# A change to a kernel

A Trainium2 kernel in raw Bass. Each change is traced through the code before it is run; then its result is given, and at the end why.

## The inputs

From the reference program:

~~~python
kernel_name = 'mk_adj_resnorm_d2_adj_64_5a3f1b'
~~~

The reference program's inputs, by name, type and shape:

~~~text
x: float32 [8, 3000, 64]
adj: float32 [8, 3000, 3000]
L0_gnn_kernel: float32 [4, 64, 16]
L0_gnn_attention_kernel: float32 [4, 64, 16]
L0_gnn_attention_kernel_2: float32 [4, 64, 16]
L0_gnn_bias: float32 [1, 1, 4, 16]
L1_gnn_Wm0: float32 [64, 64]
L1_gnn_Ws0: float32 [64, 64]
L1_gnn_b0: float32 [64]
L1_gnn_Wm1: float32 [64, 64]
L1_gnn_Ws1: float32 [64, 64]
L1_gnn_b1: float32 [64]
L1_gnn_Wm2: float32 [64, 64]
L1_gnn_Ws2: float32 [64, 64]
L1_gnn_b2: float32 [64]
~~~

## The kernel

This version passes the check below.

~~~python
from contextlib import ExitStack
import concourse.bass as bass
from concourse import mybir
F32 = mybir.dt.float32
BF16 = mybir.dt.bfloat16
FP8 = mybir.dt.float8e4
U8 = mybir.dt.uint8
ALU = mybir.AluOpType
ACT = mybir.ActivationFunctionType
AX = mybir.AxisListType
B, N, F = 8, 3000, 64
H, D = 4, 16
HD = H * D
P = 125
T = N // P
CT = 4
C = CT * P
NC = N // C
PIECE = 2 * C
NJ = N // PIECE
BPP = PIECE // P
LAYERS = 3
PAIRS = H // 2
KS = 6 * D
KX = KS + 2
V = D + 1
UNITS = CT * NJ * H
assert UNITS == T * PAIRS
PIECES = CT * NJ
LAG = 3
BIG = 2.0 ** 35
ONE8 = 56.0
EPS = 1e-5
NEG = -3.0e38
PART_S = (0, 0, 1, 1, 0, 2)
PART_O = (0, 1, 0, 1, 2, 0)
def region_plan():
    plan = [(4 * p + 1, "mask", p) for p in range(PIECES)]
    plan += [(12 * t + 14, "shift", t) for t in range(CT)]
    return sorted(plan)
PLAN = region_plan()
MISC_A, MISC_B = len(PLAN), 1
MISC_GRAPH = NC * (MISC_A + MISC_B)
TURN_OF = {(kind, i): n for n, (_, kind, i) in enumerate(PLAN)}
def build(nc, x, adj, kernel, att1, att2, bias, wm, ws, bb, out):
    scratch = nc.dram_tensor("scratch", (3, 2 * HD, N), BF16, kind="Internal").ap()
    with ExitStack() as ctx:
        def sb(name, shape, dt):
            return ctx.enter_context(nc.sbuf_tensor(name, shape, dt))
        def psum(name, shape, dt):
            return ctx.enter_context(nc.psum_tensor(name, shape, dt))
        def sem(name):
            return ctx.enter_context(nc.semaphore(name))
        AT = sb("AT", [P, T, N], U8)
        MT = sb("MT", [P, 2, T, C], BF16)
        FO = sb("FO", [KX, H, N], BF16)
        FS = sb("FS", [KS, 3, H, C], BF16)
        FQ = sb("FQ", [KX, 2, H, C], BF16)
        A32 = sb("A32", [P, 2, PIECE], F32)
        M16 = sb("M16", [P, 3, PIECE], BF16)
        E = sb("E", [128, 4, PIECE], F32)
        VA = sb("VA", [P, T, H, V], F32)
        OT = sb("OT", [128, C], F32)
        ON = sb("ON", [P, CT, H, V], F32)
        H0 = sb("H0", [P, T, HD], F32)
        ident = sb("ident", [128, 128], F32)
        ident16 = sb("ident16", [128, 128], BF16)
        cm = sb("cm", [P, H, NJ], F32)
        mx = sb("mx", [P, H], F32)
        sh = sb("sh", [P, H], F32)
        sh2 = sb("sh2", [P, H], F32)
        shift = sb("shift", [P, H, 2], BF16)
        den = sb("den", [P, CT, H], F32)
        rden = sb("rden", [P, CT, H], F32)
        wqk = sb("wqk", [F, 2 * HD], F32)
        wv = sb("wv", [F, HD], F32)
        biasb = sb("biasb", [P, HD], F32)
        HT = sb("HT", [F + 1, N], F32)
        W3 = sb("W3", [F + 1, LAYERS, 2 * F], F32)
        floor = sb("floor", [P, LAYERS], F32)
        mean = sb("mean", [P, T], F32)
        var = sb("var", [P, T], F32)
        std = sb("std", [P, T], F32)
        rstd = sb("rstd", [P, T], F32)
        work = MT[:, :, :, :].rearrange("p a t c -> p (a t c)").bitcast(F32)
        TF = T * F
        X = work[:, 0:TF].rearrange("p (t f) -> p t f", f=F)
        HC = work[:, TF:2 * TF].rearrange("p (t f) -> p t f", f=F)
        SELF = work[:, 2 * TF:3 * TF].rearrange("p (t f) -> p t f", f=F)
        TMP = work[:, 3 * TF:4 * TF].rearrange("p (t f) -> p t f", f=F)
        M3 = work[:, 4 * TF:4 * TF + T * 3 * F // 2].bitcast(BF16).rearrange("p (t c) -> p t c", c=3 * F)
        assert 4 * TF + T * 3 * F // 2 <= T * C
        free = E[:, :, :].rearrange("p s c -> p (s c)")
        xin = free[0:P, 0:2 * CT * F].rearrange("p (s t f) -> p s t f", s=2, f=F)
        at = 2 * CT * F
        xT = free[0:F, at:at + 2 * C].rearrange("p (s c) -> p s c", s=2)
        at += 2 * C
        rest = free[:, at:at + C]
        at += C
        parts = free[:, at:at + 3 * C].bitcast(BF16).rearrange("p (s a c) -> p s a c", s=2, a=3)
        assert at + 3 * C <= 4 * PIECE and 2 * HD == 128
        pA = psum("pA", [128, 2, 512], F32)
        pB = psum("pB", [128, 2, 2, 512], F32)
        pO = psum("pO", [128, 512], F32)
        misc = psum("misc", [128, 512], F32)
        misc16 = misc[:, :].bitcast(BF16).rearrange("p (b c) -> p b c", c=128)
        pAcc = pB[:, :, :, :].rearrange("p a b c -> p (a b) c")
        w_loaded = sem("w_loaded")
        consts = sem("consts")
        ident_step = sem("ident_step")
        w_turned = sem("w_turned")
        w_placed = sem("w_placed")
        x_in = [sem("x_in0"), sem("x_in1")]
        x_turned = sem("x_turned")
        x_sb = sem("x_sb")
        proj_full = sem("proj_full")
        val_full = sem("val_full")
        high_done = sem("high_done")
        val_done = sem("val_done")
        rest_done = sem("rest_done")
        mid_done = sem("mid_done")
        parts_done = sem("parts_done")
        scr_out = [sem("scr_out0"), sem("scr_out1")]
        fo_in = sem("fo_in")
        fs_in = sem("fs_in")
        a_in = [sem("a_in0"), sem("a_in1")]
        m16_ready = sem("m16_ready")
        fq_ready = sem("fq_ready")
        sn_full = sem("sn_full")
        max_done = sem("max_done")
        stat = sem("stat")
        shift_done = sem("shift_done")
        misc_full = sem("misc_full")
        misc_done = sem("misc_done")
        at_done = sem("at_done")
        sm_full = sem("sm_full")
        relu_done = sem("relu_done")
        sx_full = sem("sx_full")
        exp_done = sem("exp_done")
        pv_done = sem("pv_done")
        ot_done = sem("ot_done")
        fin = sem("fin")
        x_res = sem("x_res")
        ln = sem("ln")
        std_done = sem("std_done")
        x1_done = sem("x1_done")
        hc_ready = sem("hc_ready")
        ht_full = sem("ht_full")
        ht_done = sem("ht_done")
        wx_full = sem("wx_full")
        self_done = sem("self_done")
        m3_step = sem("m3_step")
        m3_done = sem("m3_done")
        acc_full = sem("acc_full")
        acc_done = sem("acc_done")
        add_done = sem("add_done")
        y_done = sem("y_done")
        y_out = sem("y_out")
        passed = sem("passed")
        x_v = x.rearrange("b (t p) f -> b p t f", p=P)
        out_v = out.rearrange("b (t p) f -> b p t f", p=P)
        adj_v = adj.rearrange("b (t p) (j c) -> b t j p c", p=P, c=PIECE)
        scr_v = scratch.rearrange("a p n -> p a n")
        id_p = ident[0:P, 0:P]
        id16 = ident16[0:P, 0:P]
        def banks(ap):
            return ap.rearrange("p (a c) -> p a c", a=2)
        def chunks(b, k):
            return b * NC + k
        def turns(b, k):
            if isinstance(k, int) and k == 0:
                return b * MISC_GRAPH
            return b * MISC_GRAPH + k * (MISC_A + MISC_B) - MISC_B
        N_CONST = 7
        def apart(eng):
            eng.sem_inc(passed, 1)
        block = ctx.enter_context(nc.Block())
        @block.sync
        def _(sp):
            for dst, src in ((wqk[:, 0:HD], att1), (wqk[:, HD:2 * HD], att2), (wv[:, :], kernel)):
                sp.dma_start(dst.rearrange("f (h d) -> f h d", h=H), src.rearrange("h f d -> f h d")
                             ).then_inc(w_loaded, 16)
            sp.dma_start(biasb[:, :], bias.rearrange("a b h d -> (a b h d)").partition_broadcast(P)
                         ).then_inc(w_loaded, 16)
            for l in range(LAYERS):
                sp.dma_start(SELF[0:F, l, :], ws[l]).then_inc(w_loaded, 16)
                sp.dma_start(TMP[0:F, l, :], wm[l]).then_inc(w_loaded, 16)
            sp.wait_ge(consts, N_CONST)
            for l in range(LAYERS):
                sp.dma_start(W3[F:F + 1, l, 0:F], bb[l].unsqueeze(0)).then_inc(w_loaded, 16)
            def load_x(b, c):
                if c >= 2:
                    sp.wait_ge(x_turned, chunks(b, c) - 1)
                    apart(sp)
                sp.dma_start(xin[:, c % 2, :, :], x_v[b, :, CT * c:CT * c + CT, :]
                             ).then_inc(x_in[c % 2], 16)
            def load_queries(k, slot):
                for g in range(6):
                    sp.dma_start(FS[D * g:D * g + D, slot, :, :],
                                 scratch[PART_S[g], 0:HD, bass.ds(k * C, C)].rearrange(
                                     "(h d) n -> d h n", h=H)).then_inc(fs_in, 16)
            def load_rows(b, k):
                for p in range(PIECES):
                    sp.wait_ge(m16_ready, chunks(b, k) * PIECES + p + 1)
                    apart(sp)
                    sp.dma_start(A32[:, p % 2, :], adj_v[b, k * CT + p // NJ, p % NJ]
                                 ).then_inc(a_in[p % 2], 16)
            with sp.Fori(0, B) as b:
                sp.wait_ge(y_done, b + 1)
                apart(sp)
                load_x(b, 0)
                load_x(b, 1)
                for c in range(NC):
                    sp.wait_ge(parts_done, chunks(b, c) + 1)
                    apart(sp)
                    sp.dma_start(scr_v[:, :, C * c:C * c + C], parts[:, c % 2, :, :]
                                 ).then_inc(scr_out[c % 2], 16)
                    if c + 2 < NC:
                        load_x(b, c + 2)
                for s in scr_out:
                    sp.wait_ge(s, (b + 1) * (16 * NC // 2))
                apart(sp)
                for g in range(6):
                    sp.dma_start(FO[D * g:D * g + D, :, :],
                                 scratch[PART_O[g], HD:2 * HD, :].rearrange("(h d) n -> d h n", h=H)
                                 ).then_inc(fo_in, 16)
                load_queries(0, 0)
                load_rows(b, 0)
                load_queries(1, 1)
                with sp.Fori(1, NC - 1) as k:
                    load_rows(b, k)
                    load_queries(k + 1, (k + 1) % 3)
                load_rows(b, NC - 1)
                sp.wait_ge(relu_done, (b + 1) * (NC * UNITS))
                apart(sp)
                sp.wait_ge(at_done, (b + 1) * T)
                apart(sp)
                sp.dma_start(X, x_v[b]).then_inc(x_res, 16)
                sp.wait_ge(y_done, b + 2)
                apart(sp)
                sp.dma_start(out_v[b], HC).then_inc(y_out, 16)
                sp.wait_ge(y_out, (b + 1) * 16)
                apart(sp)
        @block.tensor
        def _(pe):
            mm = nc.tensor.matmul
            pe.wait_ge(ident_step, 3)
            pe.wait_ge(w_loaded, 16 * (4 + 3 * LAYERS))
            for l in range(LAYERS):
                for o, w in ((0, SELF), (F, TMP)):
                    last = nc.tensor.transpose(pA[0:F, 0, 2 * F * l + o:2 * F * l + o + F], w[0:F, l, :],
                                               ident[0:F, 0:F])
            last.then_inc(w_turned, 1)
            pe.wait_ge(w_placed, 1)
            def prologue(b):
                for c in range(NC + 1):
                    if c < NC:
                        pe.wait_ge(x_in[c % 2], (b * (NC // 2) + c // 2 + 1) * 16)
                        if c >= 2:
                            pe.wait_ge(x_sb, chunks(b, c) - 1)
                        apart(pe)
                        for t in range(CT):
                            last = nc.tensor.transpose(pA[0:F, c % 2, P * t:P * t + P], xin[:, c % 2, t, :],
                                                       id_p)
                        last.then_inc(x_turned, 1)
                    if c >= 1:
                        d = c - 1
                        pe.wait_ge(x_sb, chunks(b, d) + 1)
                        if d >= 2:
                            pe.wait_ge(rest_done, chunks(b, d) - 1)
                            pe.wait_ge(val_done, chunks(b, d) - 1)
                        mm(pB[:, 0, d % 2, 0:C], wqk[:, :], xT[:, d % 2, :], start=True, stop=True
                           ).then_inc(proj_full, 1)
                        for t in range(CT):
                            last = mm(pB[0:P, 1, d % 2, F * t:F * t + F], xT[:, d % 2, P * t:P * t + P],
                                      wv[:, :], start=True, stop=True)
                        last.then_inc(val_full, 1)
            def scores_a(b, k, u):
                t, j, h = u // (NJ * H), u // H % NJ, u % H
                if u == 0:
                    pe.wait_ge(fs_in, (chunks(b, k) + 1) * 96)
                pe.wait_ge(max_done, chunks(b, k) * UNITS + u + 1)
                for a in range(2):
                    last = mm(pA[0:P, a, 0:C], FS[:, k % 3, h, P * t:P * t + P],
                              FO[0:KS, h, PIECE * j + C * a:PIECE * j + C * a + C], start=True, stop=True)
                last.then_inc(sn_full, 1)
            def turn(b, k, kind, i):
                n = turns(b, k) + TURN_OF[kind, i]
                pe.wait_ge(misc_done, n + 1)
                if kind == "mask":
                    pe.wait_ge(m16_ready, chunks(b, k) * PIECES + i + 3)
                    for s in range(BPP):
                        last = nc.tensor.transpose(misc16[0:P, s, 0:P], M16[:, i % 3, P * s:P * s + P], id16)
                else:
                    pe.wait_ge(shift_done, chunks(b, k) * CT + i + 1)
                    for h in range(H):
                        last = nc.tensor.transpose(misc16[KS:KX, h, 0:P], shift[:, h, :], id16)
                last.then_inc(misc_full, 1)
            def scores_b(b, k, u):
                i, pair = u // PAIRS, u % PAIRS
                pe.wait_ge(exp_done, chunks(b, k) * UNITS + u + 1)
                for a in range(2):
                    h = 2 * pair + a
                    last = mm(pB[0:P, u % 2, a, 0:C], FO[0:KS, h, P * i:P * i + P], FS[:, k % 3, h, :],
                              start=True, stop=True)
                last.then_inc(sm_full, 1)
            def exponent_b(b, k, u):
                i, pair = u // PAIRS, u % PAIRS
                if u == 0:
                    pe.wait_ge(fq_ready, chunks(b, k) + 1)
                    pe.wait_ge(misc_done, turns(b, k + 1) + 1)
                pe.wait_ge(relu_done, chunks(b, k) * UNITS + u + 1)
                for a in range(2):
                    h = 2 * pair + a
                    last = mm(pB[0:P, u % 2, a, 0:C], FO[0:KX, h, P * i:P * i + P], FQ[:, k % 2, h, :],
                              start=False, stop=True, skip_group_check=True)
                last.then_inc(sx_full, 1)
            def values_b(b, k, i):
                pe.wait_ge(exp_done, chunks(b, k) * UNITS + 2 * i + 4)
                for h in range(H):
                    last = mm(pO[32 * h:32 * h + V, 0:C], VA[:, i, h, :],
                              E[0:P, (2 * i + h // 2) % 4, C * (h % 2):C * (h % 2) + C],
                              start=(i == 0), stop=(i == T - 1))
                last.then_inc(pv_done, 1)
            def region(b, k, a, bb_):
                lag = LAG if a and bb_ else 0
                plan = list(PLAN) if a else []
                for s in range(UNITS + (4 if bb_ else 0)):
                    if bb_ and s < UNITS:
                        scores_b(b, k - 1, s)
                    if a and 0 <= s - lag < UNITS:
                        scores_a(b, k, s - lag)
                    if bb_ and 1 <= s <= UNITS:
                        exponent_b(b, k - 1, s - 1)
                    if bb_ and s >= 4 and s % 2 == 0:
                        values_b(b, k - 1, (s - 4) // 2)
                    while plan and plan[0][0] == s - lag:
                        turn(b, k, *plan.pop(0)[1:])
                for _, kind, i in plan:
                    turn(b, k, kind, i)
                if bb_:
                    pe.wait_ge(ot_done, (chunks(b, k - 1) + 1) * H)
                    n = turns(b, k) + (MISC_A if a else 0)
                    pe.wait_ge(misc_done, n + 1)
                    apart(pe)
                    for t in range(CT):
                        last = nc.tensor.transpose(misc[0:P, 128 * t:128 * t + 128], OT[:, P * t:P * t + P],
                                                   ident[:, :])
                    last.then_inc(misc_full, 1)
            wx = (pO, misc)
            def layer(b, l):
                n = b * LAYERS + l
                pe.wait_ge(hc_ready, b * (LAYERS + 1) + l + 1)
                for g in range(NC + 1):
                    if g < NC:
                        if g >= 2:
                            pe.wait_ge(ht_done, n * NC + g - 1)
                        apart(pe)
                        for t in range(CT):
                            last = nc.tensor.transpose(pA[0:F, g % 2, P * t:P * t + P], HC[:, CT * g + t, :],
                                                       id_p)
                        last.then_inc(ht_full, 1)
                    if g >= 1:
                        d = g - 1
                        pe.wait_ge(ht_done, n * NC + d + 1)
                        if d >= 2:
                            pe.wait_ge(m3_done, n * NC + d - 1)
                            pe.wait_ge(self_done, n * NC + d - 1)
                        for t in range(CT):
                            q = C * d + P * t
                            last = mm(wx[d % 2][0:P, 2 * F * t:2 * F * t + 2 * F], HT[:, q:q + P],
                                      W3[:, l, :], start=True, stop=True)
                        last.then_inc(wx_full, 1)
                pe.wait_ge(m3_done, (n + 1) * NC)
                apart(pe)
                for t in range(T):
                    if t % 2 == 0 and t >= 8:
                        pe.wait_ge(acc_done, n * (T // 2) + t // 2 - 3)
                        apart(pe)
                    for i in range(T):
                        last = mm(pAcc[0:P, t // 2 % 4, 3 * F * (t % 2):3 * F * (t % 2) + 3 * F],
                                  AT[:, i, P * t:P * t + P].bitcast(FP8), M3[:, i, :],
                                  start=(i == 0), stop=(i == T - 1))
                    if t % 2:
                        last.then_inc(acc_full, 1)
            with pe.Fori(0, B) as b:
                prologue(b)
                pe.wait_ge(fo_in, (b + 1) * 96)
                region(b, 0, True, False)
                with pe.Fori(1, NC) as k:
                    region(b, k, True, True)
                region(b, NC, False, True)
                with pe.Fori(0, LAYERS) as l:
                    layer(b, l)
        @block.vector
        def _(dve):
            v = nc.vector
            v.memset(FO[KS:KX, :, :], 1.0).then_inc(consts, 1)
            v.memset(VA[:, :, :, :], 1.0).then_inc(consts, 1)
            v.memset(OT[:, :], 0.0).then_inc(consts, 1)
            v.memset(W3[:, :, :], 0.0).then_inc(consts, 1)
            v.memset(HT[F:F + 1, :], 1.0).then_inc(consts, 1)
            v.memset(floor[:, 0:LAYERS - 1], 0.0).then_inc(consts, 1)
            v.memset(floor[:, LAYERS - 1:LAYERS], NEG).then_inc(consts, 1)
            dve.sem_inc(max_done, 1)
            dve.sem_inc(y_done, 1)
            dve.sem_inc(exp_done, 2)
            dve.sem_inc(misc_done, 1)
            dve.sem_inc(m16_ready, 2)
            dve.wait_ge(consts, N_CONST)
            def prologue(b):
                for c in range(NC):
                    n = chunks(b, c) + 1
                    dve.wait_ge(high_done, n)
                    if c >= 1:
                        dve.wait_ge(parts_done, n - 1)
                    v.tensor_tensor(rest, pB[:, 0, c % 2, 0:C], parts[:, c % 2, 0, :], ALU.subtract
                                    ).then_inc(rest_done, 1)
                    dve.wait_ge(rest_done, n)
                    v.tensor_copy(parts[:, c % 2, 1, :], rest).then_inc(mid_done, 1)
                    dve.wait_ge(mid_done, n)
                    v.tensor_tensor(parts[:, c % 2, 2, :], rest, parts[:, c % 2, 1, :], ALU.subtract
                                    ).then_inc(parts_done, 1)
            def maximum_a(b, k, u):
                p, h = u // H, u % H
                if h == 0:
                    dve.wait_ge(m16_ready, chunks(b, k) * PIECES + p + 3)
                dve.wait_ge(sn_full, chunks(b, k) * UNITS + u + 1)
                apart(dve)
                v.tensor_tensor_reduce(pA[0:P, :, 0:C], pA[0:P, :, 0:C], banks(M16[:, p % 3, :]), 1.0, NEG,
                                       ALU.add, ALU.max, cm[:, h, p % NJ:p % NJ + 1]).then_inc(max_done, 1)
            def shifts_a(b, k, t):
                n = (chunks(b, k) * CT + t) * 4
                dve.wait_ge(max_done, chunks(b, k) * UNITS + (t + 1) * NJ * H + 1)
                v.tensor_reduce(mx[:, :], cm[:, :, :], AX.X, ALU.max).then_inc(stat, 1)
                dve.wait_ge(stat, n + 1)
                v.tensor_scalar(sh2[:, :], mx[:, :], -1.25, None, ALU.mult).then_inc(stat, 1)
                dve.wait_ge(stat, n + 2)
                v.scalar_tensor_tensor(out=sh[:, :], in0=mx[:, :], scalar=-0.25, op0=ALU.mult,
                                       in1=sh2[:, :], op1=ALU.min).then_inc(stat, 1)
                dve.wait_ge(stat, n + 3)
                v.tensor_copy(shift[:, :, 0], sh[:, :]).then_inc(stat, 1)
                dve.wait_ge(stat, n + 4)
                v.tensor_tensor(shift[:, :, 1], sh[:, :], shift[:, :, 0], ALU.subtract
                                ).then_inc(shift_done, 1)
            def relu_b(b, k, u):
                if u == 0:
                    dve.wait_ge(misc_done, turns(b, k + 1) + 1)
                dve.wait_ge(sm_full, chunks(b, k) * UNITS + u + 1)
                i = u // PAIRS
                v.scalar_tensor_tensor(out=pB[0:P, u % 2, :, 0:C], in0=pB[0:P, u % 2, :, 0:C], scalar=0.0,
                                       op0=ALU.max, in1=MT[:, k % 2, i, :].unsqueeze(1).broadcast_to([P, 2, C]),
                                       op1=ALU.add).then_inc(relu_done, 1)
            def finish_b(b, k, n):
                f = chunks(b, k) * 5
                h0 = H0[:, bass.ds(k * CT, CT), :]
                h04 = h0.rearrange("p t (h d) -> p t h d", h=H)
                dve.wait_ge(misc_done, n + 2)
                v.tensor_scalar(den[:, :, :], ON[:, :, :, D], 1e-30, None, ALU.max).then_inc(fin, 1)
                dve.wait_ge(fin, f + 1)
                v.reciprocal(rden[:, :, :], den[:, :, :]).then_inc(fin, 1)
                dve.wait_ge(fin, f + 2)
                v.tensor_tensor(h04, ON[:, :, :, 0:D], rden[:, :, :].unsqueeze(3).broadcast_to([P, CT, H, D]),
                                ALU.mult).then_inc(fin, 1)
                dve.wait_ge(fin, f + 3)
                v.tensor_tensor(h0, h0, biasb[:, :].unsqueeze(1).broadcast_to([P, CT, HD]), ALU.add
                                ).then_inc(fin, 1)
                dve.wait_ge(fin, f + 4)
                v.tensor_scalar(h0, h0, 0.0, None, ALU.max).then_inc(fin, 1)
            def region(b, k, a, bb_):
                lag = LAG if a and bb_ else 0
                for s in range(UNITS + lag):
                    if a and 0 <= s - lag < UNITS:
                        maximum_a(b, k, s - lag)
                        if (s - lag + 1) % (NJ * H) == 0:
                            shifts_a(b, k, (s - lag) // (NJ * H))
                    if bb_ and s < UNITS:
                        relu_b(b, k - 1, s)
                if bb_:
                    finish_b(b, k - 1, turns(b, k) + (MISC_A if a else 0))
            def layernorm(n, m, first_in, dst, done):
                def bc(s):
                    return s[:, :].unsqueeze(2).broadcast_to([P, T, F])
                v.tensor_tensor(X, X, first_in, ALU.add).then_inc(ln, 1)
                dve.wait_ge(ln, n + 1)
                v.tensor_reduce(mean[:, :], X, AX.X, ALU.add).then_inc(ln, 1)
                dve.wait_ge(ln, n + 2)
                v.tensor_scalar(mean[:, :], mean[:, :], 1.0 / F, None, ALU.mult).then_inc(ln, 1)
                dve.wait_ge(ln, n + 3)
                v.tensor_tensor(X, X, bc(mean), ALU.subtract).then_inc(ln, 1)
                dve.wait_ge(ln, n + 4)
                v.tensor_tensor(TMP, X, X, ALU.mult).then_inc(ln, 1)
                dve.wait_ge(ln, n + 5)
                v.tensor_reduce(var[:, :], TMP, AX.X, ALU.add).then_inc(ln, 1)
                dve.wait_ge(ln, n + 6)
                v.tensor_scalar(var[:, :], var[:, :], 1.0 / F, EPS, ALU.mult, ALU.add).then_inc(ln, 1)
                dve.wait_ge(std_done, m)
                v.reciprocal(rstd[:, :], std[:, :]).then_inc(ln, 1)
                dve.wait_ge(ln, n + 8)
                v.tensor_tensor(dst, X, bc(rstd), ALU.mult).then_inc(done, 1)
            def layer(b, l):
                n = b * LAYERS + l
                for g in range(NC):
                    q = slice(CT * g, CT * g + CT)
                    wxm = wx[g % 2][0:P, :].rearrange("p (t c) -> p t c", t=CT)[:, :, F:2 * F]
                    dve.wait_ge(self_done, n * NC + g + 1)
                    if g >= 1:
                        dve.wait_ge(m3_done, n * NC + g)
                    v.tensor_tensor(TMP[:, q, :], wxm, M3[:, q, 0:F], ALU.subtract).then_inc(m3_step, 1)
                    dve.wait_ge(m3_step, (n * NC + g) * 2 + 1)
                    v.tensor_copy(M3[:, q, F:2 * F], TMP[:, q, :]).then_inc(m3_step, 1)
                    dve.wait_ge(m3_step, (n * NC + g) * 2 + 2)
                    v.tensor_tensor(M3[:, q, 2 * F:3 * F], TMP[:, q, :], M3[:, q, F:2 * F], ALU.subtract
                                    ).then_inc(m3_done, 1)
                for q in range(T // 2):
                    m = n * (T // 2) + q + 1
                    dve.wait_ge(acc_full, m)
                    v.tensor_reduce(TMP[:, 2 * q:2 * q + 2, :],
                                    pAcc[0:P, q % 4, 0:6 * F].rearrange("p (t a f) -> p t f a", t=2, a=3),
                                    AX.X, ALU.add).then_inc(acc_done, 1)
                    dve.wait_ge(acc_done, m)
                    v.tensor_tensor(HC[:, 2 * q:2 * q + 2, :], TMP[:, 2 * q:2 * q + 2, :],
                                    SELF[:, 2 * q:2 * q + 2, :], ALU.add).then_inc(add_done, 1)
                dve.wait_ge(add_done, (n + 1) * (T // 2))
                v.tensor_scalar(HC, HC, floor[:, bass.ds(l, 1)], None, ALU.max).then_inc(hc_ready, 1)
            wx = (pO, misc)
            with dve.Fori(0, B) as b:
                prologue(b)
                region(b, 0, True, False)
                with dve.Fori(1, NC) as k:
                    region(b, k, True, True)
                region(b, NC, False, True)
                dve.wait_ge(x_res, (b + 1) * 16)
                dve.wait_ge(fin, (b + 1) * (5 * NC))
                layernorm(b * 16, b * 2 + 1, H0[:, :, :], HC, hc_ready)
                with dve.Fori(0, LAYERS) as l:
                    layer(b, l)
                dve.wait_ge(x1_done, b + 1)
                dve.wait_ge(hc_ready, (b + 1) * (LAYERS + 1))
                layernorm(b * 16 + 8, b * 2 + 2, HC, HC, y_done)
        @block.scalar
        def _(act):
            cp = nc.scalar.copy
            act.wait_ge(consts, N_CONST)
            act.wait_ge(w_turned, 1)
            cp(W3[0:F, :, :], pA[0:F, 0, 0:2 * F * LAYERS].rearrange("p (l c) -> p l c", l=LAYERS)
               ).then_inc(w_placed, 1)
            def prologue(b):
                for c in range(NC + 1):
                    if c < NC:
                        act.wait_ge(x_turned, chunks(b, c) + 1)
                        if c >= 2:
                            act.wait_ge(val_full, chunks(b, c) - 1)
                        cp(xT[:, c % 2, :], pA[0:F, c % 2, 0:C]).then_inc(x_sb, 1)
                    if c >= 1:
                        d = c - 1
                        act.wait_ge(proj_full, chunks(b, d) + 1)
                        if d >= 2:
                            act.wait_ge(scr_out[d % 2], (b * (NC // 2) + d // 2) * 16)
                        cp(parts[:, d % 2, 0, :], pB[:, 0, d % 2, 0:C]).then_inc(high_done, 1)
                        act.wait_ge(val_full, chunks(b, d) + 1)
                        cp(VA[:, CT * d:CT * d + CT, :, 0:D],
                           pB[0:P, 1, d % 2, 0:CT * F].rearrange("p (t h d) -> p t h d", t=CT, h=H)
                           ).then_inc(val_done, 1)
            def empty(b, k, kind, i):
                act.wait_ge(misc_full, turns(b, k) + TURN_OF[kind, i] + 1)
                if kind == "mask":
                    t, j = i // NJ, i % NJ
                    cp(MT[:, k % 2, BPP * j:BPP * j + BPP, P * t:P * t + P], misc16[0:P, :, 0:P]
                       ).then_inc(misc_done, 1)
                else:
                    cp(FQ[KS:KX, k % 2, :, P * i:P * i + P], misc16[KS:KX, 0:H, 0:P]).then_inc(misc_done, 1)
            def exp_b(b, k, u):
                act.wait_ge(sx_full, chunks(b, k) * UNITS + u + 1)
                if u >= 4:
                    act.wait_ge(pv_done, chunks(b, k) * T + u // 2 - 1)
                nc.scalar.activation(banks(E[0:P, u % 4, :]), pB[0:P, u % 2, :, 0:C], ACT.Exp, scale=0.2
                                     ).then_inc(exp_done, 1)
            def region(b, k, a, bb_):
                lag = LAG if a and bb_ else 0
                plan = list(PLAN) if a else []
                for s in range(UNITS + (4 if bb_ else 0)):
                    if bb_ and 1 <= s <= UNITS:
                        exp_b(b, k - 1, s - 1)
                    while plan and plan[0][0] == s - lag:
                        empty(b, k, *plan.pop(0)[1:])
                if bb_:
                    act.wait_ge(pv_done, (chunks(b, k - 1) + 1) * T)
                    for h in range(H):
                        cp(OT[32 * h:32 * h + V, :], pO[32 * h:32 * h + V, 0:C]).then_inc(ot_done, 1)
                for _, kind, i in plan:
                    empty(b, k, kind, i)
                if bb_:
                    act.wait_ge(misc_full, turns(b, k) + (MISC_A if a else 0) + 1)
                    cp(ON[:, :, :, :], misc[0:P, :].rearrange("p (t h v) -> p t h v", t=CT, h=H)[:, :, :, 0:V]
                       ).then_inc(misc_done, 1)
            def root(n, m):
                act.wait_ge(ln, n + 7)
                nc.scalar.activation(std[:, :], var[:, :], ACT.Sqrt).then_inc(std_done, 1)
            wx = (pO, misc)
            def layer(b, l):
                n = b * LAYERS + l
                for g in range(NC + 1):
                    if g < NC:
                        act.wait_ge(ht_full, n * NC + g + 1)
                        cp(HT[0:F, C * g:C * g + C], pA[0:F, g % 2, 0:C]).then_inc(ht_done, 1)
                    if g >= 1:
                        d = g - 1
                        q = slice(CT * d, CT * d + CT)
                        w = wx[d % 2][0:P, :].rearrange("p (t c) -> p t c", t=CT)
                        act.wait_ge(wx_full, n * NC + d + 1)
                        cp(M3[:, q, 0:F], w[:, :, F:2 * F])
                        cp(SELF[:, q, :], w[:, :, 0:F]).then_inc(self_done, 1)
            with act.Fori(0, B) as b:
                prologue(b)
                region(b, 0, True, False)
                with act.Fori(1, NC) as k:
                    region(b, k, True, True)
                region(b, NC, False, True)
                root(b * 16, 0)
                act.wait_ge(hc_ready, b * (LAYERS + 1) + 1)
                cp(X, HC).then_inc(x1_done, 1)
                with act.Fori(0, LAYERS) as l:
                    layer(b, l)
                root(b * 16 + 8, 1)
        @block.gpsimd
        def _(pool):
            g = nc.gpsimd
            g.memset(ident[:, :], 0.0).then_inc(ident_step, 1)
            pool.wait_ge(ident_step, 1)
            g.affine_select(out=ident[:, :], in_=ident[:, :], compare_op=ALU.not_equal, fill=1.0, base=0,
                            pattern=[[-1, 128]], channel_multiplier=1).then_inc(ident_step, 1)
            pool.wait_ge(ident_step, 2)
            g.tensor_copy(ident16[:, :], ident[:, :]).then_inc(ident_step, 1)
            def quarter(b, k):
                pool.wait_ge(fs_in, (chunks(b, k) + 1) * 96)
                if k >= 2:
                    pool.wait_ge(sx_full, chunks(b, k - 1) * UNITS)
                apart(pool)
                g.tensor_scalar(FQ[0:KS, k % 2, :, :], FS[:, k % 3, :, :], 0.25, 1.0, ALU.mult, ALU.mult
                                ).then_inc(fq_ready, 1)
            def mask(b, k, p):
                pool.wait_ge(a_in[p % 2], (chunks(b, k) * (PIECES // 2) + p // 2 + 1) * 16)
                if p >= 3:
                    pool.wait_ge(max_done, chunks(b, k) * UNITS + (p - 2) * H + 1)
                    pool.wait_ge(misc_full, turns(b, k) + TURN_OF["mask", p - 3] + 1)
                elif k >= 1:
                    pool.wait_ge(max_done, chunks(b, k - 1) * UNITS + (p - 2 + PIECES) * H + 1)
                    pool.wait_ge(misc_full, turns(b, k - 1) + TURN_OF["mask", p - 3 + PIECES] + 1)
                apart(pool)
                g.tensor_scalar(M16[:, p % 3, :], A32[:, p % 2, :], -1.0, BIG, ALU.add, ALU.mult
                                ).then_inc(m16_ready, 1)
            def adjacency8(b, k, t):
                pool.wait_ge(misc_done, turns(b, k) + TURN_OF["mask", NJ * t + NJ - 1] + 2)
                q = C * k + P * t
                apart(pool)
                g.tensor_scalar(AT[:, :, q:q + P], MT[:, k % 2, :, P * t:P * t + P], ONE8 / BIG, ONE8,
                                ALU.mult, ALU.add).then_inc(at_done, 1)
            with pool.Fori(0, B) as b:
                for k in range(NC):
                    quarter(b, k)
                    for p in range(PIECES):
                        mask(b, k, p)
                        if p % NJ == NJ - 1 and p >= 2 * NJ - 1:
                            adjacency8(b, k, p // NJ - 1)
                    adjacency8(b, k, CT - 1)
_INS = ["x", "adj", "L0_gnn_kernel", "L0_gnn_attention_kernel", "L0_gnn_attention_kernel_2", "L0_gnn_bias",
        "L1_gnn_Wm0", "L1_gnn_Ws0", "L1_gnn_b0", "L1_gnn_Wm1", "L1_gnn_Ws1", "L1_gnn_b1",
        "L1_gnn_Wm2", "L1_gnn_Ws2", "L1_gnn_b2"]
def kernel(**inputs):
    import concourse.bacc as bacc
    import numpy as np
    from concourse.bass_utils import run_bass_kernel_spmd
    nc = bacc.Bacc("TRN2", target_bir_lowering=False, num_devices=1, dynamic_dma_scratch_size=1024)
    arrays, args = {}, {}
    for name in _INS:
        a = np.ascontiguousarray(inputs[name])
        arrays[f"in_{name}"] = a
        args[name] = nc.dram_tensor(f"in_{name}", a.shape, mybir.dt.from_np(a.dtype), kind="ExternalInput").ap()
    out = nc.dram_tensor("out_0", (B, N, F), F32, kind="ExternalOutput").ap()
    build(nc, args["x"], args["adj"], args["L0_gnn_kernel"], args["L0_gnn_attention_kernel"],
          args["L0_gnn_attention_kernel_2"], args["L0_gnn_bias"],
          [args[f"L1_gnn_Wm{l}"] for l in range(LAYERS)], [args[f"L1_gnn_Ws{l}"] for l in range(LAYERS)],
          [args[f"L1_gnn_b{l}"] for l in range(LAYERS)], out)
    r = run_bass_kernel_spmd(nc, [arrays], core_ids=[0])
    return r.results[0]["out_0"]
~~~

## The check

Each version is built for the chip and then run in the instruction-level simulator with its race detector on. The run must end, and the outputs must be finite and agree with the reference within bounds. A version can fail by a data race, a semaphore race, a deadlock, NaN or inf, wrong values, a read of memory that it has not written, or a refusal by the build. The simulator fills memory that was never written with NaN and refuses most reads of bytes that still belong to an earlier tile.

## Change 1, to the kernel above

~~~diff
--- before.py
+++ after.py
@@ -165,6 +165,10 @@
         id16 = ident16[0:P, 0:P]
         def banks(ap):
             return ap.rearrange("p (a c) -> p a c", a=2)
+        def bank_a(both, u):
+            return (pA[:, :, :], pB[:, 0, :, :], pB[:, 1, :, :])[0 if both else u % 3]
+        def bank_b(both, u):
+            return (pB[:, 0, :, :], pB[:, 1, :, :], pA[:, :, :])[u % 2 if both else u % 3]
         def chunks(b, k):
             return b * NC + k
         def turns(b, k):
@@ -275,13 +279,16 @@
                             last = mm(pB[0:P, 1, d % 2, F * t:F * t + F], xT[:, d % 2, P * t:P * t + P],
                                       wv[:, :], start=True, stop=True)
                         last.then_inc(val_full, 1)
-            def scores_a(b, k, u):
+            def scores_a(b, k, u, both):
                 t, j, h = u // (NJ * H), u // H % NJ, u % H
                 if u == 0:
                     pe.wait_ge(fs_in, (chunks(b, k) + 1) * 96)
-                pe.wait_ge(max_done, chunks(b, k) * UNITS + u + 1)
+                if both:
+                    pe.wait_ge(max_done, chunks(b, k) * UNITS + u + 1)
+                elif u >= 3:
+                    pe.wait_ge(max_done, chunks(b, k) * UNITS + u - 1)
                 for a in range(2):
-                    last = mm(pA[0:P, a, 0:C], FS[:, k % 3, h, P * t:P * t + P],
+                    last = mm(bank_a(both, u)[0:P, a, 0:C], FS[:, k % 3, h, P * t:P * t + P],
                               FO[0:KS, h, PIECE * j + C * a:PIECE * j + C * a + C], start=True, stop=True)
                 last.then_inc(sn_full, 1)
             def turn(b, k, kind, i):
@@ -296,15 +303,15 @@
                     for h in range(H):
                         last = nc.tensor.transpose(misc16[KS:KX, h, 0:P], shift[:, h, :], id16)
                 last.then_inc(misc_full, 1)
-            def scores_b(b, k, u):
+            def scores_b(b, k, u, both):
                 i, pair = u // PAIRS, u % PAIRS
-                pe.wait_ge(exp_done, chunks(b, k) * UNITS + u + 1)
+                pe.wait_ge(exp_done, chunks(b, k) * UNITS + u + (1 if both else 0))
                 for a in range(2):
                     h = 2 * pair + a
-                    last = mm(pB[0:P, u % 2, a, 0:C], FO[0:KS, h, P * i:P * i + P], FS[:, k % 3, h, :],
+                    last = mm(bank_b(both, u)[0:P, a, 0:C], FO[0:KS, h, P * i:P * i + P], FS[:, k % 3, h, :],
                               start=True, stop=True)
                 last.then_inc(sm_full, 1)
-            def exponent_b(b, k, u):
+            def exponent_b(b, k, u, both):
                 i, pair = u // PAIRS, u % PAIRS
                 if u == 0:
                     pe.wait_ge(fq_ready, chunks(b, k) + 1)
@@ -312,7 +319,7 @@
                 pe.wait_ge(relu_done, chunks(b, k) * UNITS + u + 1)
                 for a in range(2):
                     h = 2 * pair + a
-                    last = mm(pB[0:P, u % 2, a, 0:C], FO[0:KX, h, P * i:P * i + P], FQ[:, k % 2, h, :],
+                    last = mm(bank_b(both, u)[0:P, a, 0:C], FO[0:KX, h, P * i:P * i + P], FQ[:, k % 2, h, :],
                               start=False, stop=True, skip_group_check=True)
                 last.then_inc(sx_full, 1)
             def values_b(b, k, i):
@@ -323,19 +330,28 @@
                               start=(i == 0), stop=(i == T - 1))
                 last.then_inc(pv_done, 1)
             def region(b, k, a, bb_):
-                lag = LAG if a and bb_ else 0
+                both = a and bb_
+                lag = LAG if both else 0
+                ahead = 1 if both else 2
                 plan = list(PLAN) if a else []
-                for s in range(UNITS + (4 if bb_ else 0)):
-                    if bb_ and s < UNITS:
-                        scores_b(b, k - 1, s)
-                    if a and 0 <= s - lag < UNITS:
-                        scores_a(b, k, s - lag)
+                if bb_:
+                    for u in range(ahead):
+                        scores_b(b, k - 1, u, both)
+                for s in range(UNITS + 4):
                     if bb_ and 1 <= s <= UNITS:
-                        exponent_b(b, k - 1, s - 1)
+                        exponent_b(b, k - 1, s - 1, both)
                     if bb_ and s >= 4 and s % 2 == 0:
                         values_b(b, k - 1, (s - 4) // 2)
-                    while plan and plan[0][0] == s - lag:
-                        turn(b, k, *plan.pop(0)[1:])
+                    u = s + 1 - lag
+                    if a and 0 <= u < UNITS + lag:
+                        if s == 0 and lag == 0:
+                            scores_a(b, k, 0, both)
+                        if u < UNITS:
+                            scores_a(b, k, u, both)
+                        while plan and plan[0][0] <= u:
+                            turn(b, k, *plan.pop(0)[1:])
+                    if bb_ and s + ahead < UNITS:
+                        scores_b(b, k - 1, s + ahead, both)
                 for _, kind, i in plan:
                     turn(b, k, kind, i)
                 if bb_:
@@ -421,13 +437,14 @@
                     dve.wait_ge(mid_done, n)
                     v.tensor_tensor(parts[:, c % 2, 2, :], rest, parts[:, c % 2, 1, :], ALU.subtract
                                     ).then_inc(parts_done, 1)
-            def maximum_a(b, k, u):
+            def maximum_a(b, k, u, both):
                 p, h = u // H, u % H
                 if h == 0:
                     dve.wait_ge(m16_ready, chunks(b, k) * PIECES + p + 3)
                 dve.wait_ge(sn_full, chunks(b, k) * UNITS + u + 1)
                 apart(dve)
-                v.tensor_tensor_reduce(pA[0:P, :, 0:C], pA[0:P, :, 0:C], banks(M16[:, p % 3, :]), 1.0, NEG,
+                pu = bank_a(both, u)[0:P, :, 0:C]
+                v.tensor_tensor_reduce(pu, pu, banks(M16[:, p % 3, :]), 1.0, NEG,
                                        ALU.add, ALU.max, cm[:, h, p % NJ:p % NJ + 1]).then_inc(max_done, 1)
             def shifts_a(b, k, t):
                 n = (chunks(b, k) * CT + t) * 4
@@ -443,12 +460,13 @@
                 dve.wait_ge(stat, n + 4)
                 v.tensor_tensor(shift[:, :, 1], sh[:, :], shift[:, :, 0], ALU.subtract
                                 ).then_inc(shift_done, 1)
-            def relu_b(b, k, u):
+            def relu_b(b, k, u, both):
                 if u == 0:
                     dve.wait_ge(misc_done, turns(b, k + 1) + 1)
                 dve.wait_ge(sm_full, chunks(b, k) * UNITS + u + 1)
                 i = u // PAIRS
-                v.scalar_tensor_tensor(out=pB[0:P, u % 2, :, 0:C], in0=pB[0:P, u % 2, :, 0:C], scalar=0.0,
+                pu = bank_b(both, u)[0:P, :, 0:C]
+                v.scalar_tensor_tensor(out=pu, in0=pu, scalar=0.0,
                                        op0=ALU.max, in1=MT[:, k % 2, i, :].unsqueeze(1).broadcast_to([P, 2, C]),
                                        op1=ALU.add).then_inc(relu_done, 1)
             def finish_b(b, k, n):
@@ -471,11 +489,11 @@
                 lag = LAG if a and bb_ else 0
                 for s in range(UNITS + lag):
                     if a and 0 <= s - lag < UNITS:
-                        maximum_a(b, k, s - lag)
+                        maximum_a(b, k, s - lag, bb_)
                         if (s - lag + 1) % (NJ * H) == 0:
                             shifts_a(b, k, (s - lag) // (NJ * H))
                     if bb_ and s < UNITS:
-                        relu_b(b, k - 1, s)
+                        relu_b(b, k - 1, s, a)
                 if bb_:
                     finish_b(b, k - 1, turns(b, k) + (MISC_A if a else 0))
             def layernorm(n, m, first_in, dst, done):
@@ -570,19 +588,19 @@
                        ).then_inc(misc_done, 1)
                 else:
                     cp(FQ[KS:KX, k % 2, :, P * i:P * i + P], misc16[KS:KX, 0:H, 0:P]).then_inc(misc_done, 1)
-            def exp_b(b, k, u):
+            def exp_b(b, k, u, both):
                 act.wait_ge(sx_full, chunks(b, k) * UNITS + u + 1)
                 if u >= 4:
                     act.wait_ge(pv_done, chunks(b, k) * T + u // 2 - 1)
-                nc.scalar.activation(banks(E[0:P, u % 4, :]), pB[0:P, u % 2, :, 0:C], ACT.Exp, scale=0.2
+                nc.scalar.activation(banks(E[0:P, u % 4, :]), bank_b(both, u)[0:P, :, 0:C], ACT.Exp, scale=0.2
                                      ).then_inc(exp_done, 1)
             def region(b, k, a, bb_):
                 lag = LAG if a and bb_ else 0
                 plan = list(PLAN) if a else []
-                for s in range(UNITS + (4 if bb_ else 0)):
+                for s in range(UNITS + 4):
                     if bb_ and 1 <= s <= UNITS:
-                        exp_b(b, k - 1, s - 1)
-                    while plan and plan[0][0] == s - lag:
+                        exp_b(b, k - 1, s - 1, a)
+                    while plan and plan[0][0] <= s - lag:
                         empty(b, k, *plan.pop(0)[1:])
                 if bb_:
                     act.wait_ge(pv_done, (chunks(b, k - 1) + 1) * T)
~~~

### Trace

1. Inventory, in diff order.
 - `bank_a`/`bank_b` are new. In one-sided regions, units rotate over three bank pairs of `pA`/`pB`; with `both`, the old assignment stays.
 - `scores_a`: the `max_done` wait changes, and for u<3 it is dropped when not `both`. The output goes to `bank_a`.
 - `scores_b`: the `exp_done` threshold drops by 1 when not `both`. The output goes to `bank_b`.
 - `exponent_b`: operand `bank_b`.
 - PE `region`: new issue order, with scores issued ahead by 1 or 2.
 - `maximum_a`, `relu_b`, `exp_b`: operands through the helpers, with matching flags.
 - ScalarE `region`: the loop always runs to UNITS+4, and the plan test becomes `<=`.

2. Constants: T=24, C=500, NC=6, PIECE=1000, NJ=3, UNITS=48, PIECES=12. Plan positions are masks at 1,5,...,45 and shifts at 14,26,38,50. Banks: `pA` 2, `pB` 4, `pO` 1, `misc` 1, which makes 8. No tensor is added. Each half of a helper's pair is one bank, and a 500-column fp32 output is 2000 bytes, within 2 KiB. VectorE still has a single PSUM tensor input per instruction; the other (`M16`, `MT`) is in SBUF.

3. Do the flags agree across engines? PE uses `both = a and bb_`. `maximum_a(..., bb_)` runs only with a true, and `relu_b(..., a)` and `exp_b(..., a)` only with bb_ true. All pick the same pair.

4. Region with both sides. PE issues `scores_b(0)` first. Step s issues `exponent_b(s-1)`, values, `scores_a(s-2)`, turns, `scores_b(s+1)`. `scores_b(s+1)` waits `exp_done` for u+1=s+2; the initial 2 means units up to s-1 are complete, and `exponent_b(s-1)` was just issued. VectorE step s runs `maximum_a(s-3)`, whose scores PE issued at step s-1, then `relu_b(s)`, whose scores also came at s-1. At s=10, `scores_a(8)` waits for maximum 7, which VectorE reaches at its step 10 with only `relu_b(9)` in front; `scores_b(9)` was issued at PE step 8. No cycle appears.

5. Does the order of `misc` turns stay equal on PE and ScalarE? With both sides, u=s-2 tops out at 49, so shift 3 (position 50) is left for the trailing loop, before the OT transposes. ScalarE's s-lag tops out at 48 and also leaves it to its trailing loop, before the ON copy. With a alone, PE leaves it trailing and ScalarE pops it at s=50. The sequence of uses is the same.

6. Last region (b alone). PE issues units 0 and 1, then `scores_b(s+2)`. For u=3 the wait `exp_done >= base+3` means unit 0 is complete, which freed `pB[:,0]`. For u=47 it means unit 44 is complete, and 44%3 = 47%3 = 2. Units 0 and 1 have thresholds that would allow the previous region's exps 46 and 47 to be open. The previous region's `pe.wait_ge(ot_done, ...)` closes this, since ScalarE increments it after `pv_done` for all rows. Unit 2 overwrites `pA`, last read by maximum 47; the turn of shift 3 waited `shift_done`, which follows that maximum.

7. First region into region 1: `scores_b(0)` writes `pB[:,0]`, used by maximum 46 (46%3=1). The trailing turn of shift 3 waits `shift_done >= chunks*CT+4`, after all 48 maxima. Ordered.

8. First region, later units: u=3 waits `max_done >= base+2`, and the initial 1 leaves one maximum, unit 0, complete. u=47 needs unit 44 complete. The rotation by three is protected from u=3 on.

9. Units 0, 1 and 2 of the first region have no bank wait at all. Who last touched these pairs in the prologue? Unit 0, `pA`: ScalarE's `xT` copies; PE waited `x_sb >= chunks(b,5)+1`. Closed.

10. Unit 1, `pB[:,0]`: the readers are ScalarE's copy to `parts` (`high_done`) and VectorE's `tensor_tensor(rest, pB[:, 0, ...])`. The SP queue loads FO only after `parts_done` for c=5 and both `scr_out` waits, and PE waits `fo_in >= (b+1)*96`. `parts_done` follows `rest_done` and `high_done` of chunk 5. Closed by that chain.

11. Unit 2, `pB[:,1]`: the reader is ScalarE's value copy, `cp(VA[...], pB[0:P, 1, d % 2, 0:CT * F]...)`, which increments `val_done`. PE's last wait on it is at d=5, `pe.wait_ge(val_done, chunks(b, d) - 1)`, that is 6b+4: chunks 0 to 3. The copy of chunk 4 stands before the chunk 5 high copy on ScalarE, and the Trainium skill's PSUM page gives that queue as strict FIFO. The copy of chunk 5 stands after `high_done` of chunk 5, waits also on `val_full`, and reads `pB[0:P,1,1,0:256]`.

12. Does anything between that copy and unit 2 reach PE? `fo_in` carries `high_done(5)`, not `val_done(5)`. `fs_in` comes from the same SP queue. PE's order is scores 0, scores 1, the mask 0 turn, scores 2. That turn waits `misc_done >= turns(b,0)+0+1 = 42*0+1... `

13. Correction of the number in step 12: PLAN has 12+4=16 entries, so `MISC_GRAPH` is 6*17=102 and the threshold is 102b+1. VectorE's initial increment plus earlier graphs' turns satisfy it, so it shows nothing about this graph's prologue. Its other wait, `m16_ready >= 72b+3`, is met by GpSimd after `a_in`, and for k=0, p=0 `mask` has no wait on ScalarE. `quarter(b, 0)` waits only `fs_in`. Unit 2 itself skips `max_done`, and any maximum would order only VectorE, which never waited `val_done`.

14. So PE's start matmul for u=2, a=1 writes `pB[0:P,1,1,0:500]`, while ScalarE's chunk 5 copy may not have read columns 0:256 of that bank. The DMA round trips make the copy early in practice, but no wait orders the two. The skill's PSUM page says a TensorE write against a ScalarE read of the same bank and quadrant is a collision, and wants semaphores per bank. Before the change, the first write to `pB` after the prologue came in region 1, after turns had waited on `misc_done` from ScalarE copies placed behind the value copy; moving A units into `pB` removed that cover.

15. Weighing: slot rotation, turn order and waits in the other regions hold, and no deadlock or wrong bank appears. The fault found is the unordered write at unit 2 of the first region, present for every graph from b=0. A detector that follows semaphore order should report a data race between TensorE and ScalarE on `pB`. The remaining doubt is whether it flags a pair well separated in simulated time.

Verdict before the run: it fails with a data race (chance of passing: 12 in 100).

### Result

The version failed with a data race.

~~~text
PsumBankConflict: PSUM bank conflict (core 0): PE WRITE(pB) and the earlier Activation READ(pB) both use PSUM bank 5, partitions 0-31, and nothing orders them: the earlier instruction is Activation instruction #19 and engine PE is only synchronized with Activation instructions through #18.
Prior Instruction I-5351 : ACT TensorCopy wait:S[val_full]>=R[Activation_tmp_5333] out=[dt.float32@VA_set+1360:[[1632, 125], [17, 16], [1, 16]]] in=[dt.float32@pB_set+1536:[[2048, 125], [1, 256]]]  update:S[val_done]++1
Current Instruction I-760 :  PE Matmult out=[dt.float32@pB_set+1536:[[2048, 125], [1, 500]]] in=[dt.bfloat16@FO_set+6500:[[12000, 96], [1, 500]], dt.bfloat16@FS_set+1000:[[6000, 96], [1, 125]]] start_tensor_calc=True stop_tensor_calc=True tile_size=(128, 128) tile_position=(0, 0)  update:S[sn_full]++1
~~~

## Trying a fix

Steps 11 to 14 found this fault. PE instruction `I-760` is unit 2, `a=1`; ACT instruction `I-5351` (number 19) is the chunk 5 copy into `VA`. PE's knowledge of ACT ends at number 18, the high copy; a wait for all six `val_done` increments closes it.

~~~diff
--- before.py
+++ after.py
@@ -403,4 +403,5 @@
                 prologue(b)
                 pe.wait_ge(fo_in, (b + 1) * 96)
+                pe.wait_ge(val_done, (b + 1) * NC)
                 region(b, 0, True, False)
                 with pe.Fori(1, NC) as k:
~~~

ScalarE increments `val_done` six times per graph, so `(b + 1) * NC` counts the chunk 5 copy. That copy needs only `val_full`, which PE issued in `prologue`, so no cycle arises. The next graph's increments follow new `val_full` increments and so come after the wait. Units 0 and 1 and the later rotation already hold. The remaining risk is a fault hidden later in the regions, since the run stopped at the first pass. Chance of passing: 90 in 100.

The patched version passed the check.

The pass confirms that the named pair is ordered and that no hidden fault appears in this check; the patched version was not run on a chip. The wait cures the race. It stands before unit 0, though unit 2 is the first to need it, so it also orders the chunk 5 copy before units 0 and 1, which do not touch its bank. "That copy needs only `val_full`" is false: ScalarE passes its `proj_full` and `scr_out` waits first, which `fo_in` already implies.

## Why change 1 failed

The Trainium skill's PSUM page gives the deciding rule: a TensorE write and a ScalarE read of one bank and quadrant must be ordered. In the original kernel, region 0's score matmuls wrote only `pA`, its turns wrote `misc`, and later `misc_done` waits covered the copy. On a chip an overlap would be a collision; the DMA round trips make one unlikely, and no chip run shows it.

The trace in hindsight. Steps 11, 12 and 14 decided it, and the message's write and read are the ones they named.

Step 12 is false at "42*0+1": 17 uses per chunk times 6 is 102, so the threshold is 102b+1, as step 13 put right.

The result settles step 15's doubt whether a pair far apart in simulated time is flagged. The patched version's pass supports the rotation and turn order of steps 4 to 8 in the simulator. The trace named no second fault, and none showed.

To carry over. When a change lets a phase write PSUM banks that the previous phase used, list the last access to each bank on every other engine, reads and writes alike, and find the wait that carries an increment made by that access or by a later compute instruction or drain of its engine, as `misc_done` did in the original kernel. A wait reached through the instruction just before it on the same engine falls one short.
